# Attention on the tensor engine: the probabilities-times-values product can be issued in two column halves around the second score matmul

A Trainium2 kernel in raw Bass, reviewed for correctness before it was run.

## The reference

~~~python
import numpy as np
import jax
import jax.numpy as jnp
def _softmax(x, axis=-1):
    return jax.nn.softmax(x, axis=axis)
def _gelu(x):
    return jax.nn.gelu(x, approximate=True)
def _silu(x):
    return jax.nn.silu(x)
def _sigmoid(x):
    return jax.nn.sigmoid(x)
def _layernorm(x, axis=-1, eps=1e-05):
    m = jnp.mean(x, axis=axis, keepdims=True)
    v = jnp.var(x, axis=axis, keepdims=True)
    return (x - m) / jnp.sqrt(v + eps)
def _scatter_add(tgt, idx, src, axis=0):
    return tgt.at[idx].add(src)
def _segment_sum(src, seg, n):
    return jax.ops.segment_sum(src, seg, n)
kernel_name = 'mk_macaron_d1_jaxref_r4_e17090'
def setup_inputs(seed: int=0):
    np.random.seed(seed)
    _w = jnp.asarray
    def _L0_attn_setup():
        import jax, jax.numpy as jnp
        import numpy as np
        H = 16
        def _alibi_slopes(n):
            start = 2.0 ** (-2.0 ** (-(np.log2(n) - 3)))
            return np.array([start * start ** i for i in range(n)], dtype=np.float32)
        key = jax.random.key(seed)
        ks = jax.random.split(key, 6)
        B, L, C = (2, 512, 256)
        scale = 0.02
        return {'q': jax.random.normal(ks[0], (B, L, C), dtype=jnp.float32), 'Wq': jax.random.normal(ks[1], (C, C), dtype=jnp.float32) * scale, 'Wk': jax.random.normal(ks[2], (C, C), dtype=jnp.float32) * scale, 'Wv': jax.random.normal(ks[3], (C, C), dtype=jnp.float32) * scale, 'Wo': jax.random.normal(ks[4], (C, C), dtype=jnp.float32) * scale, 'bo': jax.random.normal(ks[5], (C,), dtype=jnp.float32) * scale}
    _L0_attn_in = _L0_attn_setup()
    def _L0_ffn_setup():
        import jax, jax.numpy as jnp
        import numpy as np
        DIM = 256
        HIDDEN = 768
        SCALE = 1.0 / 127.0
        def _dequant(w_int, dtype):
            return w_int.astype(dtype) * jnp.asarray(SCALE, dtype)
        key = jax.random.key(seed)
        k_x, k_g, k_u, k_d = jax.random.split(key, 4)
        x = jax.random.normal(k_x, (4, 512, DIM), dtype=jnp.float32)
        w_gate = jax.random.randint(k_g, (HIDDEN, DIM), -127, 128, dtype=jnp.int32)
        w_up = jax.random.randint(k_u, (HIDDEN, DIM), -127, 128, dtype=jnp.int32)
        w_down = jax.random.randint(k_d, (DIM, HIDDEN), -127, 128, dtype=jnp.int32)
        return {'x': x, 'w_gate': w_gate, 'w_up': w_up, 'w_down': w_down}
    _L0_ffn_in = _L0_ffn_setup()
    _d = {'L0_attn_q': _L0_attn_in['q'], 'L0_attn_Wq': _L0_attn_in['Wq'], 'L0_attn_Wk': _L0_attn_in['Wk'], 'L0_attn_Wv': _L0_attn_in['Wv'], 'L0_attn_Wo': _L0_attn_in['Wo'], 'L0_attn_bo': _L0_attn_in['bo'], 'L0_ffn_w_gate': _L0_ffn_in['w_gate'], 'L0_ffn_w_up': _L0_ffn_in['w_up'], 'L0_ffn_w_down': _L0_ffn_in['w_down']}
    _x0 = _d['L0_attn_q']
    _d['L0_attn_q'] = jax.random.normal(jax.random.fold_in(jax.random.key(seed), 1), (8, 512, 256), dtype=_x0.dtype)
    del _x0
    return _d
def reference(L0_attn_q, L0_attn_Wq, L0_attn_Wk, L0_attn_Wv, L0_attn_Wo, L0_attn_bo, L0_ffn_w_gate, L0_ffn_w_up, L0_ffn_w_down):
    def _L0_attn_ref(q, Wq, Wk, Wv, Wo, bo):
        import jax, jax.numpy as jnp
        import numpy as np
        H = 16
        def _alibi_slopes(n):
            start = 2.0 ** (-2.0 ** (-(np.log2(n) - 3)))
            return np.array([start * start ** i for i in range(n)], dtype=np.float32)
        B, L, C = q.shape
        D = C // H
        inv_sqrt_d = jnp.asarray(D, q.dtype) ** (-0.5)
        def proj(x, W):
            return (x @ W.T).reshape(B, L, H, D).transpose(0, 2, 1, 3)
        qh, kh, vh = (proj(q, Wq), proj(q, Wk), proj(q, Wv))
        pos = jnp.arange(L)
        rel = jnp.abs(pos[None, :] - pos[:, None]).astype(q.dtype)
        slopes = jnp.asarray(_alibi_slopes(H), dtype=q.dtype)
        bias = (-slopes)[:, None, None] * rel
        scores = jnp.einsum('bhld,bhsd->bhls', qh, kh) * inv_sqrt_d + bias[None]
        attn = jax.nn.softmax(scores, axis=-1)
        out = jnp.einsum('bhls,bhsd->bhld', attn, vh)
        out = out.transpose(0, 2, 1, 3).reshape(B, L, C)
        return out @ Wo.T + bo
    def _L0_ffn_ref(x, w_gate, w_up, w_down):
        import jax, jax.numpy as jnp
        import numpy as np
        DIM = 256
        HIDDEN = 768
        SCALE = 1.0 / 127.0
        def _dequant(w_int, dtype):
            return w_int.astype(dtype) * jnp.asarray(SCALE, dtype)
        wg = _dequant(w_gate, x.dtype)
        wu = _dequant(w_up, x.dtype)
        wd = _dequant(w_down, x.dtype)
        gate = jnp.einsum('bsd,hd->bsh', x, wg)
        up = jnp.einsum('bsd,hd->bsh', x, wu)
        h = jax.nn.silu(gate) * up
        return jnp.einsum('bsh,dh->bsd', h, wd)
    x = L0_attn_q
    x = x + 0.5 * _L0_ffn_ref(_layernorm(x, axis=-1), L0_ffn_w_gate, L0_ffn_w_up, L0_ffn_w_down)
    x = x + _L0_attn_ref(_layernorm(x, axis=-1), L0_attn_Wq, L0_attn_Wk, L0_attn_Wv, L0_attn_Wo, L0_attn_bo)
    x = x + 0.5 * _L0_ffn_ref(_layernorm(x, axis=-1), L0_ffn_w_gate, L0_ffn_w_up, L0_ffn_w_down)
    return x
_drawn_inputs = setup_inputs
def setup_inputs(seed=0):
    import zlib
    import numpy as np
    out = dict(_drawn_inputs(seed))
    spreads = {}
    factors = {'L0_attn_Wq': 35.652,
     'L0_attn_Wk': 35.332,
     'L0_attn_Wv': 34.73,
     'L0_attn_Wo': 34.803,
     'L0_attn_bo': 64.0}
    for name, (base, spread) in spreads.items():
        noise = np.random.default_rng([zlib.crc32(name.encode()), seed]).standard_normal(out[name].shape)
        drawn = base * np.exp(spread * noise) if base else spread * noise
        out[name] = jnp.asarray(drawn.astype(out[name].dtype))
    for name, factor in factors.items():
        out[name] = (out[name] * factor).astype(out[name].dtype)
    return out
~~~

## The kernel before

This version passed the check below.

Parts that the change does not touch are left out, as marked.

~~~python
from contextlib import ExitStack
import numpy as np
import concourse.bass as bass
from concourse import mybir
F32 = mybir.dt.float32
F32R = mybir.dt.float32r
I32 = mybir.dt.int32
ALU = mybir.AluOpType
ACT = mybir.ActivationFunctionType
P = 128
B, L, C = 8, 512, 256
H, D = 16, 16
FF = 768
TT = L // P
KC = C // P
FT = FF // P
QH = 4
NQ = H // QH
STEPS = 2 * TT
NSEG = 6
HALVES = (0, 43, 85)
TERMS = 3
ROW_BIAS = TERMS * D
ROW_MAX = ROW_BIAS + 2 * NSEG
ROWS = ROW_MAX + 2
GROUP = 64
NP = H // 2
CHUNKS = 2
MOVES = 16 * 2 * TERMS
DEQ = float(np.float32(1.0 / 127.0))
EXACT = 4096.0
EPS = 1e-5
MAGIC = float(0x5F3759DF)
NEWTON = 3
LINKS = 3 + 3 * NEWTON
LN_OPS = TT + TT + LINKS
# ... lines 37 to 39 left out
def head_of(n, j, i):
    return QH * n + j + 2 * i
HEADS_IN_ORDER = [head_of(n, j, i) for n in range(NQ) for j in range(2) for i in range(2)]
SLOPE_UNITS = [float(slopes()[0]), 1.0]
def tables():
# ... lines 45 to 53 left out
    qb = np.zeros((2, 2 * NSEG, NP, L), np.float32)
    for n in range(NQ):
        for j in range(2):
            for i in range(2):
# ... lines 58 to 62 left out
    for e in range(2):
        at = e * P + np.arange(P)
        far = np.abs(at - centre[half[at] // 2])
        over = (half[at][None, :] == half[at][:, None]) & (far[None, :] > far[:, None])
        excess = np.where(over, 2.0 * np.abs(at[None, :] - at[:, None]), 0.0)
        by_head = -slopes().astype(np.float64)[HEADS_IN_ORDER]
        diag[:, e] = np.exp(by_head[None, :, None] * excess[:, None, :])
    scale = np.array([D ** -0.5 / np.float32(SLOPE_UNITS[p % 2]) for p in range(P)], np.float32).reshape(P, 1)
    return {"q_bias": qb, "k_bias": kb, "diag_table": diag, "eye_table": np.eye(P, dtype=np.float32), "q_scale": scale}
FILLS = {
    (0, 1): "xt0_next", (0, 3): "xt1_next", (0, 4): "max1", (0, 5): "heads3_prev", (0, 7): "qk0_next",
    (1, 1): "turn0_prev", (1, 3): "qk1_next", (1, 4): "max2", (1, 5): "heads0", (1, 7): "qk2_next",
    (2, 1): "turn1_prev", (2, 3): "v0_next", (2, 4): "max3", (2, 5): "heads1", (2, 7): "qk3_next",
    (3, 1): "v1_next", (3, 3): "out0_prev", (3, 4): "max0_next", (3, 5): "heads2", (3, 7): "out1_prev",
}
ALL_FILLS = list(FILLS.values())
BANKS_BEFORE = {"qk0_next": 4, "qk1_next": 5, "v0_next": 4, "v1_next": 5, "qk2_next": 4, "qk3_next": 5, "max0_next": 4}
FILLS_BEFORE = list(BANKS_BEFORE)
FIRST_ROWS_AT = {2: range(0, 2), 3: range(2, TT)}
FIRST_TURN_AT = (4, 1)
FIRST_AT = {(4, 4): "qk0_next", (4, 5): "qk1_next", (5, 0): "v0_next", (5, 1): "v1_next", (5, 2): "qk2_next", (5, 3): "qk3_next"}
FIRST_MAX_AT = {(B - 3, 5): range(0, 2), (B - 2, 0): range(2, 4), (B - 2, 2): range(4, 6), (B - 2, 4): range(6, 8),
                (B - 2, 5): range(8, 10), **{(B - 1, f): range(2 * f + 10, 2 * f + 12) for f in range(FT)}}
FIRST_MAX_DOWN = {2: range(22, 24), 4: range(24, 26)}
FIRST_V = 5
LAST_BLOCKS_AT = {(2, 3): 0, (2, 6): 1, (3, 1): 2, (3, 3): 3}
APPLY_AT = {(1, 2): 0, (1, 4): 1, (1, 6): 2, (2, 2): 3}
FIRST_ROWS_C_AT = {(1, 3): 0, (1, 6): 1, (2, 3): 2, (3, 1): 3}
PLACE_AT = {(3, 4): 0, (3, 5): 1, (3, 6): 2}
DIVIDE_LATER, SPLIT_LATER = 2, 2
FIRST_FILLS = [f for f in ALL_FILLS if not f.endswith("_prev")]
LAST_FILLS = [f for f in ALL_FILLS if not f.endswith("_next") or f.startswith("xt")]
TAIL_FILLS = ["heads3_prev", "turn0_prev", "turn1_prev", "out0_prev", "out1_prev"]
TAIL_AT = {(0, 1): "heads3_prev", (1, 1): "turn0_prev", (1, 4): "turn1_prev", (2, 1): "out0_prev", (2, 4): "out1_prev"}
IN_ORDER = ([(-1, f) for f in FILLS_BEFORE] + [(0, f) for f in FIRST_FILLS] +
            [(b, f) for b in range(1, B - 1) for f in ALL_FILLS] +
            [(B - 1, f) for f in LAST_FILLS] + [(B, f) for f in TAIL_FILLS])
MAX_TILES = 2 * NQ * STEPS
MAX_LEAD = 26
def max_tiles_at(b, step):
    made = MAX_LEAD + 2 * step
    return range(made, min(made + 2, MAX_TILES) if b == B - 1 else made + 2)
SPLIT_POOL, SPLIT_DVE, HEADS, OUT = ("qk", "turn"), ("xt",), ("heads",), ("out",)
SPLIT = SPLIT_POOL + SPLIT_DVE
STAGED = SPLIT + HEADS + OUT
def count_before(b, name, kinds):
    return len([f for _, f in IN_ORDER[:IN_ORDER.index((b, name))] if f.startswith(kinds)])
def fill_no(b, name):
    return count_before(b, name, ("",))
def slot_of(b, name):
    return count_before(b, name, STAGED) % 2
def two_before(b, name):
    staged = [(c, f) for c, f in IN_ORDER if f.startswith(STAGED)]
    i = staged.index((b, name))
    return staged[i - 2] if i >= 2 else None
def build_program(nc, d_x, d_wgu, d_wdn, d_watt, d_bo, d_qb, d_kb, d_diag, d_eye, d_scale, d_out):
    d_qrows = nc.dram_tensor("q_rows_scratch", (2, 2 * NSEG, NP, L), F32).ap()
    d_krows = nc.dram_tensor("k_rows_scratch", (ROWS - ROW_BIAS, L), F32).ap()
    with ExitStack() as ctx:
        def sem(name):
            return ctx.enter_context(nc.semaphore(name))
        cursor = [-(-nc.sbuf_base // 32) * 32]
        def sb(name, shape, dt=F32, at=None):
            size = 4 * int(np.prod(shape[1:]))
            offset = cursor[0] if at is None else at
            if at is None:
                cursor[0] += -(-size // 32) * 32
            assert offset + size <= nc.sbuf_usable_end
            return nc.alloc_sbuf_tensor_at(name, shape, dt, offset=offset)
        def here():
            return cursor[0]
        x_sb = sb("x_sb", [P, B * TT * C])
        wgu_r = sb("wgu_r", [P, KC, 2 * FF], F32R, at=here())
        wgu = sb("wgu", [P, KC, 2 * FF])
        wdn_r = sb("wdn_r", [P, FT, C], F32R, at=here())
        wdn = sb("wdn", [P, FT, C])
        wqkv = sb("wqkv", [P, 2, KC, 3 * C], F32R)
        wo = sb("wo", [P, 2, KC, C], F32R)
        bo = sb("bo", [P, C])
        eye = sb("eye", [P, P])
        diag = sb("diag", [P, 2, H, P])
        q_scale = sb("q_scale", [P, 1])
        q_aug = [sb(f"q_aug{side}", [P, NP, L], F32R) for side in range(2)]
        wgu_i = sb("wgu_i", [P, KC, 2 * FF], I32, at=here())
        wdn_i = sb("wdn_i", [P, FT, C], I32, at=here() + 4 * KC * 2 * FF)
        k_aug0 = sb("k_aug0", [P, NP, L], F32R)
        v_aug = sb("v_aug", [P, TT, H, 2 * D])
        xn = sb("xn", [P, TT, C])
        xnt = sb("xnt", [P, 2, KC, L], F32R)
        row_max = sb("row_max", [P, 2, 2, 2, TT])
        max_in = sb("max_in", [P, 2, 2, 2, TT])
        den = sb("den", [P, 2, TT, QH, 1])
        stats = sb("stats", [P, 2, TT, 6])
        mean_var = sb("mean_var", [P, 2, TT, 2])
# ... lines 157 to 170 left out
        cursor[0] = own
        probs = sb("probs", [P, 2, QH, L])
        k_aug = [k_aug0, sb("k_aug1", [P, NP, L], F32R)]
        v_new = sb("v_new", [P, TT, C])
        max_row = sb("max_row", [2 * TT * QH, P], F32R)
        cursor[0] = max(here(), ffn_end)
        parts = sb("parts", [P, 2, 2, L], F32R)
        heads_t = sb("heads_t", [P, L])
        heads = sb("heads", [P, TT, C])
        att_t = sb("att_t", [P, 2, KC, L], F32R)
        stage = sb("stage", [P, 2, L])
        ps = ctx.enter_context(nc.psum_tensor("ps", [P, 8, L], F32))
        scores_at, max_at, pv, misc = 0, 4, ps[:, 6, :], 7
        gate_at, up_at, turn_at, y_at = 0, 2, 4, 6
        def first(b):
# ... lines 186 to 188 left out
        def bank_of(b, name):
            return ps[:, BANKS_BEFORE[name] if b < 0 else misc, :]
        x_in = [sem(f"x_loaded{b}") for b in range(B)]
        gu_in = [sem(f"gu_in{k}") for k in range(KC)]
# ... lines 193 to 214 left out
        st_done, exp_done, fixed = sem("st_done"), sem("exp_done"), sem("fixed")
        pv_done, heads_t_ready, den_ready, v_ready = (sem(n) for n in ("pv_done", "heads_t_ready", "den_ready", "v_ready"))
        block = ctx.enter_context(nc.Block())
        def wait(eng, s, value):
# ... lines 219 to 225 left out
        def fills_of(b):
            return FIRST_FILLS if first(b) else LAST_FILLS if last(b) else ALL_FILLS
        def x_of(b, tile, n=1):
            at = b * (TT * C) + tile * C
            return x_sb[:, bass.ds(at, n * C)]
        def fill_parts(b, name):
            base = name.split("_")[0]
            seq = b + 1 if name.endswith("_next") else b - 1 if name.endswith("_prev") else b
            return seq, base[:-1], int(base[-1])
        def hi_and_lo(name):
            base = name.split("_")[0]
            kind, part = base[:-1], int(base[-1])
            if kind == "qk":
                return parts[:, part % 2, 0, :], parts[:, part % 2, 1, :]
            to = xnt if kind == "xt" else att_t
            return to[:, 0, part, :], to[:, 1, part, :]
        @block.sync
        def _(sp):
# ... lines 244 to 267 left out
            def move_rows(b, name):
# ... lines 269 to 272 left out
                for i in range(2):
                    for term, half in enumerate((0, 0, 1) if is_k else (0, 1, 0)):
                        at = i * GROUP + term * D
                        to = (k_aug if is_k else q_aug)[seq % 2][at:at + D, pairs, :].bitcast(F32)
                        sp.dma_start(to.rearrange("p q t -> p (q t)"),
                                     parts[i * GROUP:(i + 1) * GROUP, is_k, half, :].bitcast(F32)
# ... lines 279 to 293 left out
            for b in range(B):
                move_max(b, "max1")
                if not last(b):
                    wait(sp, st_done, b * (NQ * STEPS))
                    move_rows(b, "qk0_next")
                move_max(b, "max2")
# ... lines 300 to 313 left out
        def _(pool):
            pool.wait_ge(w_seen, KC + 2)
            nc.gpsimd.partition_all_reduce(w_top[:, :], w_max[:, KC + 1:KC + 2], P, bass.bass_isa.ReduceOp.max).then_inc(w_reduced, 1)
            def lay_ones():
                pool.wait_ge(w_ready, KC + 1)
                nc.gpsimd.memset(v_aug[:], 1.0).then_inc(ones_set, 1)
                pool.wait_ge(ones_set, 1)
            def split_hidden(w, b):
# ... lines 322 to 334 left out
                if w == 0 and b == FIRST_V:
                    pool.wait_ge(drained, fill_no(-1, "v1_next") + 1)
                    for quad in range(3):
                        place_v(0, quad)
            def place_v(b, quad):
                nc.gpsimd.tensor_copy(
                    v_aug[:, :, quad * QH:(quad + 1) * QH, 0:D],
                    v_new[:, :, quad * QH * D:(quad + 1) * QH * D].rearrange("p t (g d) -> p t g d", g=QH),
                ).then_inc(v_ready, 1)
            def split(b, name):
# ... lines 345 to 360 left out
            pool.wait_ge(att_in, 16 * 2)
            def add_bo(b, tiles):
                if first(b):
                    pool.wait_ge(first_rows_ready, TT)
# ... lines 365 to 368 left out
            add_bo(0, range(TT))
            def turn(b):
                for n in range(NQ):
                    for s in range(STEPS):
                        kt, pair = s // 2, s % 2
                        g = b * (NQ * STEPS) + n * STEPS + s
                        if (n, s) == (0, 3) and not first(b):
                            pool.wait_ge(pv_done, b * (NQ * TT))
                        if (n, s) in PLACE_AT and not last(b):
                            pool.wait_ge(pv_done, b * (NQ * TT) + (PLACE_AT[n, s] + 1) * TT)
                            pool.wait_ge(drained, fill_no(b, "v1_next") + 1)
                        pool.wait_ge(exp_done, g + 1)
# ... lines 381 to 396 left out
        def _(act):
# ... lines 398 to 435 left out
            def empty(b, name):
# ... lines 437 to 449 left out
                elif kind == "v":
                    if not (isinstance(seq, int) and seq == 0):
                        act.wait_ge(v_ready, NQ * seq)
                    nc.scalar.copy(v_new[:, 2 * part:2 * part + 2, :],
                                   bank.rearrange("p (t c) -> p t c", t=2)).then_inc(drained, 1)
                elif kind == "max":
                    quad_no = seq * NQ + part
                    wait(act, max_moved, quad_no * (16 * 2))
                    nc.scalar.copy(max_row[:, :], bank[0:2 * TT * QH, 0:P]).then_inc(drained, 1)
            def round_hi(b, name):
                seq, kind, part = fill_parts(b, name)
# ... lines 461 to 473 left out
            drain(-1, "max0_next")
            def take_heads(quad_no):
                act.wait_ge(pv_done, (quad_no + 1) * TT)
                nc.scalar.copy(heads_t[:, :], pv).then_inc(heads_t_ready, 1)
            def turn(b):
                for n in range(NQ):
                    for s in range(STEPS):
# ... lines 481 to 488 left out
                        act.wait_ge(st_done, g + 1)
                        wait(act, pv_done, quad_no * TT + kt - 1)
                        at = scores_at + 2 * pair
                        nc.scalar.activation(probs[:, kt % 2, 2 * pair:2 * pair + 2, :], ps[:, at:at + 2, :],
# ... lines 493 to 503 left out
        def _(dve):
# ... lines 505 to 512 left out
            def ln_links(at, slots, which):
                these = slice(slots[0], slots[-1] + 1)
                v, y, t = var[:, these, :], rstd[:, these, :], newton[:, these, :]
                for link in which:
# ... lines 517 to 527 left out
                    else:
                        ins = nc.vector.scalar_tensor_tensor(y, t, 1.5, y, ALU.add, ALU.mult)
                    ins.then_inc(ln_step, 1)
            def ln_apply(at, b, tiles):
                for tile in tiles:
                    dve.wait_ge(ln_step, at + LINKS)
                    nc.vector.tensor_scalar(xn[:, tile, :], x_of(b, tile), mean_var[:, 0, tile, 0:1],
                                            rstd[:, 0, tile:tile + 1], ALU.subtract, ALU.mult).then_inc(xn_ready, 1)
            def keep(at, b, slot):
                for to, of in ((kept_mean, mean_var[:, slot, :, 0]), (kept_rstd, rstd[:, slot, :])):
                    dve.wait_ge(ln_step, at + LINKS)
                    nc.vector.tensor_scalar(to[:, bass.ds(b * TT, TT)], of, 1.0, None, ALU.mult).then_inc(kept, 1)
            def apply_kept(b, tiles):
                for tile in tiles:
                    dve.wait_ge(kept, 2 * (b + 1))
                    at = b * TT + tile
                    nc.vector.tensor_scalar(xn[:, tile, :], x_of(b, tile), kept_mean[:, bass.ds(at, 1)],
                                            kept_rstd[:, bass.ds(at, 1)], ALU.subtract, ALU.mult).then_inc(xn_ready, 1)
            def first_rows_kept(tiles):
                for tile in tiles:
                    dve.wait_ge(kept, 2)
# ... lines 549 to 628 left out
            def split_weights():
# ... lines 630 to 632 left out
                nc.vector.tensor_tensor(wo[:, 1, :, :], w_att[:, :, 3 * C:4 * C], wo[:, 0, :, :].bitcast(F32),
                                        ALU.subtract).then_inc(watt_ready, 1)
            def row_maxima(b, tiles):
                for tile in tiles:
                    quad, u = tile // (2 * STEPS), tile % (2 * STEPS)
# ... lines 638 to 641 left out
                    if u == 2 * STEPS - 1:
                        negate(b * NQ + quad, quad % 2)
            def negate(quad_no, slot):
                dve.wait_ge(s1_used, (quad_no + 1) * (2 * STEPS))
                m = row_max[:, slot].rearrange("p i j t -> p i (j t)")
                hi, lo = (max_in[:, :, part].rearrange("p i j t -> p i (j t)") for part in range(2))
                nc.vector.tensor_scalar(hi.bitcast(F32R), m, -1.0, None, ALU.mult).then_inc(neg_hi, 1)
                dve.wait_ge(neg_hi, quad_no + 1)
                nc.vector.scalar_tensor_tensor(lo, m, -1.0, hi, ALU.mult, ALU.subtract).then_inc(neg_ready, 1)
            dve.wait_ge(x_in[0], 16)
            for tile in range(TT):
# ... lines 653 to 656 left out
            def largest(column, weights):
                nc.vector.tensor_reduce(w_max[:, column:column + 1], weights, mybir.AxisListType.X, ALU.max,
                                        apply_absolute_value=True).then_inc(w_seen, 1)
            dve.wait_ge(gu_in[0], 16)
            largest(0, wgu_i[:, 0, :])
# ... lines 662 to 684 left out
            def split(b, name):
                hi, lo = hi_and_lo(name)
                dve.wait_ge(split_hi, count_before(b, name, SPLIT) + 1)
                nc.vector.tensor_tensor(lo, stage[:, slot_of(b, name), :], hi.bitcast(F32), ALU.subtract
                                        ).then_inc(done[SPLIT_DVE], 1)
            def divide(b, name):
                seq, kind, part = fill_parts(b, name)
                got = stage[:, slot_of(b, name), :].rearrange("p (t g d) -> p t g d", t=TT, g=QH)
                dve.wait_ge(drained, fill_no(b, name) + 1)
                nc.vector.reciprocal(den[:, part % 2, :, :, :], got[:, :, :, D:D + 1]).then_inc(den_ready, 1)
                dve.wait_ge(den_ready, seq * NQ + part + 1)
                nc.vector.tensor_tensor(
                    heads[:, :, part * QH * D:(part + 1) * QH * D].rearrange("p t (g d) -> p t g d", g=QH),
                    got[:, :, :, 0:D], den[:, part % 2, :, :, :].to_broadcast([P, TT, QH, D]), ALU.mult
                ).then_inc(done[HEADS], 1)
            def first_rows(step):
# ... lines 701 to 709 left out
                elif step == 2:
                    ln_links(at, (0,), range(4, LINKS))
                else:
                    ln_apply(at, 0, range(TT))
            def last_blocks(step):
# ... lines 715 to 722 left out
                elif step == 2:
                    ln_links(a_done + 2 * TT, (0, 1), range(2, 7))
                else:
                    ln_links(a_done + 2 * TT, (0, 1), range(7, LINKS))
                    keep(a_done + 2 * TT, B - 2, 1)
                    keep(a_done + 2 * TT, B - 1, 0)
            def turn(b):
                for n in range(NQ):
                    for s in range(STEPS):
                        tiles = max_tiles_at(b, n * STEPS + s)
                        row_maxima(b, tiles[:1])
                        name = FILLS.get((n, s - DIVIDE_LATER))
                        if name in fills_of(b) and name.startswith(HEADS):
                            divide(b, name)
                        name = FILLS.get((n, s - SPLIT_LATER))
                        if name in fills_of(b) and name.startswith(SPLIT_DVE):
                            split(b, name)
# ... lines 740 to 743 left out
                        if b + 2 == B and (n, s) in FIRST_ROWS_C_AT:
                            first_rows(FIRST_ROWS_C_AT[n, s])
                        row_maxima(b, tiles[1:])
            turns(dve, turn)
            for tile in range(TT):
                ln_stats(0, 1, tile)
# ... lines 750 to 752 left out
        def _(pe):
            def matmul(out, lhs, rhs, start, stop, **k):
                return nc.tensor.matmul(out, lhs, rhs, start=start, stop=stop, **k)
            def turn_x(w, b):
                s = ffn[w]
                pe.wait_ge(xn_ready, TT * (2 * B + b if w == 1 else b + 1))
                if w == 1:
                    wait(pe, s["xnt_ready"], 2 * b - 2)
                else:
                    wait(pe, s["xnt_ready"], 2 * b)
                for k in range(KC):
                    for t in range(TT):
                        ins = nc.tensor.transpose(ps[:, turn_at + k, t * P:(t + 1) * P],
                                                  xn[:, t, k * P:(k + 1) * P], eye[:])
                    ins.then_inc(s["turned"], 1)
            def split_products(out, lhs, lhs_at, rhs, rhs_at, halves=range(KC)):
                for k in halves:
                    for a, c in ((0, 0), (0, 1), (1, 0)):
                        ins = matmul(out, lhs[:, a, k, lhs_at], rhs[:, c, k, rhs_at], (k, a, c) == (0, 0, 0),
                                     (k, a, c) == (KC - 1, 1, 0))
                return ins
            def fill(b, name, halves=(0, 1)):
                at = fill_no(b, name)
                seq, kind, part = fill_parts(b, name)
                tiles = [t for half in halves for t in (2 * half, 2 * half + 1)]
                bank = bank_of(b, name)
                bank_tiles = bank.rearrange("p (t c) -> p t c", t=2)
                if halves[0] == 0:
                    wait(pe, drained, at if b >= 0 or kind == "max" else at - 1)
                rows_of = xnt if b >= 0 else att_t
                if kind == "xt":
                    if halves[0] == 0:
                        pe.wait_ge(xn_ready, TT * (B + seq))
                    for t in tiles:
                        ins = nc.tensor.transpose(bank[:, t * P:(t + 1) * P], xn[:, t, part * P:(part + 1) * P], eye[:])
                elif kind == "qk":
                    if name == "qk0_next":
                        if b < 0:
                            pe.wait_ge(first_split, KC)
                            pe.wait_ge(watt_ready, 2)
                        else:
                            wait_done(pe, b, "xt1_next")
                    w0 = (part % 2) * C + (part // 2) * P
                    ins = split_products(bank, wqkv, slice(w0, w0 + P), rows_of, slice(0, L), halves)
                elif kind == "v":
                    for t in halves:
                        tok = (2 * part + t) * P
                        ins = split_products(bank_tiles[:, t, :], rows_of, slice(tok, tok + P), wqkv, slice(2 * C, 3 * C))
                elif kind == "max":
                    if halves[0] == 0:
                        pe.wait_ge(neg_ready, seq * NQ + part + 1)
                        if b < 0:
                            pe.wait_ge(s1_used, FIRST_MAX_DOWN[2][0])
                    if halves[0] == 0:
                        ins = nc.tensor.transpose(bank[0:2 * TT * QH, 0:P], max_in[:].rearrange("p i o j t -> p (i o j t)"), eye[:])
                elif kind == "heads":
                    if halves[0] == 0:
                        pe.wait_ge(heads_t_ready, seq * NQ + part + 1)
                    for t in tiles:
                        ins = nc.tensor.transpose(bank[:, t * P:(t + 1) * P], heads_t[:, t * P:(t + 1) * P], eye[:])
                elif kind == "turn":
                    if halves[0] == 0:
                        wait_done(pe, *((seq, "heads1") if part == 0 else (b, "heads3_prev")))
                    for t in tiles:
                        ins = nc.tensor.transpose(bank[:, t * P:(t + 1) * P], heads[:, t, part * P:(part + 1) * P], eye[:])
                elif kind == "out":
                    if name == "out0_prev":
                        wait_done(pe, b, "turn1_prev")
                    for t in halves:
                        tok = (2 * part + t) * P
                        ins = split_products(bank_tiles[:, t, :], att_t, slice(tok, tok + P), wo, slice(0, C))
                if halves[-1] == 1 and kind != "max":
                    ins.then_inc(filled, 1)
                if halves[0] == 0 and kind == "max":
                    ins.then_inc(filled, 1)
            def scores_for_max(b, tiles):
                for tile in tiles:
                    quad, u = (tile // (2 * STEPS)) % NQ, tile % (2 * STEPS)
                    seq = b + tile // MAX_TILES
                    pair, t, rows = 2 * quad + u // STEPS, (u % STEPS) // 2, (1 - u % 2) * GROUP
                    if u == 0 and quad == 0 and seq < 2:
                        pe.wait_ge(aug_in[seq], 16 * 4)
                    if u == 0 and quad % 2 == 0:
                        for moved in rows_moved:
                            pe.wait_ge(moved, (seq * CHUNKS + quad // 2 + 1) * MOVES)
                    if seq == 0 and tile < 2:
                        pe.wait_ge(drained, fill_no(-1, "qk3_next") + 1)
# ... lines 840 to 842 left out
                    matmul(max_bank(tile), q_aug[seq % 2][rows:rows + ROW_MAX, pair, t * P:(t + 1) * P],
                           k_aug[seq % 2][rows:rows + ROW_MAX, pair, :], True, True).then_inc(s1_done, 1)
            def ffn_turn(w, b):
                s = ffn[w]
                if w == 0:
                    pe.wait_ge(s["xnt_ready"], 2 * b + 2)
                else:
                    wait(pe, s["xnt_ready"], 2 * b)
                either(lambda weights, r: gate_up(weights[0], r, w, b))
# ... lines 852 to 861 left out
            def turn_first_rows():
                pe.wait_ge(first_rows_ready, TT)
                for k in range(KC):
                    for t in range(TT):
                        ins = nc.tensor.transpose(ps[:, turn_at + k, t * P:(t + 1) * P],
                                                  heads[:, t, k * P:(k + 1) * P], eye[:])
                    ins.then_inc(first_turned, 1)
            def gate_up(weights, dtype, w, b):
                s = ffn[w]
                for f in range(FT):
                    wait(pe, s["hid_ready"], FT * b + f - 1)
                    for which, at, done in ((0, gate_at, "gate_done"), (1, up_at, "up_done")):
                        w0 = which * FF + f * P
                        for k in range(KC):
                            for part in range(2):
                                moving = xnt[:, part, k, :]
                                ins = matmul(ps[:, at + f % 2, :], weights[:, k, w0:w0 + P],
                                             moving if dtype == F32R else moving.bitcast(F32),
                                             k == 0 and part == 0, k == KC - 1 and part == 1)
                        ins.then_inc(s[done], 1)
                    if w == 1 and (b, f) in TAIL_AT:
                        wait(pe, s["y_used"], 2 * b)
                        fill(B, TAIL_AT[b, f])
                    if w == 0 and (b, f) == FIRST_TURN_AT:
                        turn_first_rows()
                    if w == 0 and (b, f) in FIRST_AT:
                        fill(-1, FIRST_AT[b, f])
                    if w == 0 and (b, f) in FIRST_MAX_AT:
                        scores_for_max(0, FIRST_MAX_AT[b, f])
            def down(weights, dtype, w, b):
                s = ffn[w]
                for f in range(FT):
                    if f == 3 and not last(b):
                        if w == 0:
                            wait(pe, drained, len([at for at in FIRST_AT if at[0] <= b]))
                            wait(pe, s1_used, sum(len(tiles) for at, tiles in FIRST_MAX_AT.items() if at[0] <= b))
                        turn_x(w, b + 1)
                    if w == 0 and last(b):
                        if f == 0:
                            fill(-1, "max0_next")
                        if f in FIRST_MAX_DOWN:
                            scores_for_max(0, FIRST_MAX_DOWN[f])
                    for part in range(2):
                        pe.wait_ge(s["hid_lo" if part else "hid_hi"], FT * b + f + 1)
                        for t in range(TT):
                            out = ps[:, y_at + t // 2, (t % 2) * C:(t % 2 + 1) * C]
                            tokens = hid_r[:, part, f, t * P:(t + 1) * P]
                            ins = matmul(out, tokens if dtype == F32R else tokens.bitcast(F32), weights[:, f, :],
                                         f == 0 and part == 0 and t % 2 == 0, f == FT - 1 and part == 1,
                                         skip_group_check=True)
                            if f == FT - 1 and part == 1 and t % 2 == 1:
                                ins.then_inc(s["y_done"], 1)
            pe.wait_ge(eye_in, 16)
            turn_x(0, 0)
            pe.wait_ge(w_ready, KC + 1)
            pe.wait_ge(beyond_ready, 1)
            general = pe.value_load(beyond[0:1, 0:1], min_val=0, max_val=1)
            turns(pe, lambda b: ffn_turn(0, b))
            def weigh_values(quad_no, quad, kt, seq):
                pe.wait_ge(fixed, quad_no * STEPS + 2 * kt + 2)
                if kt == 0:
                    pe.wait_ge(v_ready, seq * NQ + quad + 1)
                    wait(pe, heads_t_ready, quad_no)
                for g in range(QH):
                    ins = matmul(pv[32 * g:32 * g + 32, :], v_aug[:, kt, quad * QH + g, :], probs[:, kt % 2, g, :],
                                 kt == 0, kt == TT - 1, skip_group_check=True)
                ins.then_inc(pv_done, 1)
            def scores(b, n, s, i):
                kt, pair = s // 2, s % 2
                rows = slice(i * GROUP, i * GROUP + ROWS)
                return matmul(ps[:, scores_at + 2 * pair + i, :], k_aug[b % 2][rows, 2 * n + pair, kt * P:(kt + 1) * P],
                              q_aug[b % 2][rows, 2 * n + pair, :], True, True)
            def turn(b):
                for n in range(NQ):
                    for s in range(STEPS):
                        quad_no = b * NQ + n
                        g = quad_no * STEPS + s
                        if s == 0:
                            pe.wait_ge(max_moved, (quad_no + 1) * (16 * 2))
                        wait(pe, exp_done, g - 1)
                        tiles = max_tiles_at(b, n * STEPS + s)
                        name = FILLS.get((n, s))
                        scores(b, n, s, 0)
                        if not tiles:
                            scores(b, n, s, 1).then_inc(st_done, 1)
                        scores_for_max(b, tiles[:1])
                        if s % 2 == 0:
                            if name in fills_of(b):
                                fill(b, name)
                            if s >= 4:
                                weigh_values(quad_no, n, (s - 4) // 2, b)
                            elif not (first(b) and n == 0):
                                weigh_values(quad_no - 1, (n - 1) % NQ, s // 2 + 2, b)
                        elif name in fills_of(b):
                            if first(b) and (n, s) == (0, 1):
                                pe.wait_ge(ffn[0]["y_used"], 2 * B)
                            fill(b, name)
                        if tiles:
                            scores(b, n, s, 1).then_inc(st_done, 1)
                        scores_for_max(b, tiles[1:])
            for b in range(B):
                turn(b)
            for kt in range(TT - 2, TT):
                weigh_values(B * NQ - 1, NQ - 1, kt, B - 1)
            pe.wait_ge(exp_done, B * NQ * STEPS)
            turns(pe, lambda b: ffn_turn(1, b))
def kernel(**inputs):
    import concourse.bacc as bacc
    from concourse.bass_utils import run_bass_kernel_spmd
    def laid(a):
        return np.ascontiguousarray(a)
    by_row = [head_of(2 * c + q // 2, q % 2, i) * D + d
              for c in range(CHUNKS) for i in range(2) for d in range(D) for q in range(NP // CHUNKS)]
    by_head = [h * D + d for h in HEADS_IN_ORDER for d in range(D)]
    x = np.asarray(inputs["L0_attn_q"])
    arrays = {
        "x_in": laid(x.reshape(B, TT, P, C).transpose(0, 2, 1, 3)).reshape(B, P, TT * C),
        "w_gate_up": laid(np.concatenate([np.asarray(inputs["L0_ffn_w_gate"]).T,
                                          np.asarray(inputs["L0_ffn_w_up"]).T], axis=1)),
        "w_down": laid(np.asarray(inputs["L0_ffn_w_down"]).T),
        "w_att": laid(np.concatenate([np.asarray(inputs["L0_attn_Wq"]).T[:, by_row], np.asarray(inputs["L0_attn_Wk"]).T[:, by_row],
                                      np.asarray(inputs["L0_attn_Wv"]).T[:, by_head],
                                      np.asarray(inputs["L0_attn_Wo"]).T[by_head, :]], axis=1)),
        "b_out": laid(np.asarray(inputs["L0_attn_bo"]).reshape(1, C)),
        **tables(),
    }
    nc = bacc.Bacc("TRN2", target_bir_lowering=False, num_devices=1, dynamic_dma_scratch_size=4096)
    args = [nc.dram_tensor(n, a.shape, mybir.dt.from_np(a.dtype), kind="ExternalInput").ap() for n, a in arrays.items()]
    args.append(nc.dram_tensor("x_out", (B, P, TT * C), F32, kind="ExternalOutput").ap())
    build_program(nc, *args)
    out = run_bass_kernel_spmd(nc, [arrays], core_ids=[0]).results[0]["x_out"]
    return laid(out.reshape(B, P, TT, C).transpose(0, 2, 1, 3)).reshape(B, L, C)
~~~

## The change

In most even attention steps, PE issues a full 512-column product of probabilities and values before the second score matmul, so ScalarE waits for its scores. When the next step's fill is only transposes (`TURNS`), the change issues columns 0–255 before that matmul and columns 256–511 after it and after the second row-maximum tile. `st_done` then rises earlier and PE work is spread more evenly over the two steps. `pv_done` is still raised once per key tile, by the call that reaches column `L`.

~~~diff
--- before.py
+++ after.py
@@ -104,8 +104,9 @@
     return range(made, min(made + 2, MAX_TILES) if b == B - 1 else made + 2)
 SPLIT_POOL, SPLIT_DVE, HEADS, OUT = ("qk", "turn"), ("xt",), ("heads",), ("out",)
 SPLIT = SPLIT_POOL + SPLIT_DVE
 STAGED = SPLIT + HEADS + OUT
+TURNS = ("xt", "turn", "heads")
 def count_before(b, name, kinds):
     return len([f for _, f in IN_ORDER[:IN_ORDER.index((b, name))] if f.startswith(kinds)])
 def fill_no(b, name):
     return count_before(b, name, ("",))
@@ -916,17 +917,19 @@
             pe.wait_ge(w_ready, KC + 1)
             pe.wait_ge(beyond_ready, 1)
             general = pe.value_load(beyond[0:1, 0:1], min_val=0, max_val=1)
             turns(pe, lambda b: ffn_turn(0, b))
-            def weigh_values(quad_no, quad, kt, seq):
+            def weigh_values(quad_no, quad, kt, seq, cols=((0, L),)):
                 pe.wait_ge(fixed, quad_no * STEPS + 2 * kt + 2)
                 if kt == 0:
                     pe.wait_ge(v_ready, seq * NQ + quad + 1)
                     wait(pe, heads_t_ready, quad_no)
-                for g in range(QH):
-                    ins = matmul(pv[32 * g:32 * g + 32, :], v_aug[:, kt, quad * QH + g, :], probs[:, kt % 2, g, :],
-                                 kt == 0, kt == TT - 1, skip_group_check=True)
-                ins.then_inc(pv_done, 1)
+                for lo, hi in cols:
+                    for g in range(QH):
+                        ins = matmul(pv[32 * g:32 * g + 32, lo:hi], v_aug[:, kt, quad * QH + g, :],
+                                     probs[:, kt % 2, g, lo:hi], kt == 0, kt == TT - 1, skip_group_check=True)
+                if cols[-1][1] == L:
+                    ins.then_inc(pv_done, 1)
             def scores(b, n, s, i):
                 kt, pair = s // 2, s % 2
                 rows = slice(i * GROUP, i * GROUP + ROWS)
                 return matmul(ps[:, scores_at + 2 * pair + i, :], k_aug[b % 2][rows, 2 * n + pair, kt * P:(kt + 1) * P],
@@ -947,19 +950,26 @@
                         scores_for_max(b, tiles[:1])
                         if s % 2 == 0:
                             if name in fills_of(b):
                                 fill(b, name)
+                            in_halves = tiles and FILLS[n, s + 1].startswith(TURNS)
                             if s >= 4:
-                                weigh_values(quad_no, n, (s - 4) // 2, b)
+                                values = (quad_no, n, (s - 4) // 2, b)
                             elif not (first(b) and n == 0):
-                                weigh_values(quad_no - 1, (n - 1) % NQ, s // 2 + 2, b)
+                                values = (quad_no - 1, (n - 1) % NQ, s // 2 + 2, b)
+                            else:
+                                values = ()
+                            if values:
+                                weigh_values(*values, ((0, L // 2),) if in_halves else ((0, L),))
                         elif name in fills_of(b):
                             if first(b) and (n, s) == (0, 1):
                                 pe.wait_ge(ffn[0]["y_used"], 2 * B)
                             fill(b, name)
                         if tiles:
                             scores(b, n, s, 1).then_inc(st_done, 1)
                         scores_for_max(b, tiles[1:])
+                        if s % 2 == 0 and in_halves and values:
+                            weigh_values(*values, ((L // 2, L),))
             for b in range(B):
                 turn(b)
             for kt in range(TT - 2, TT):
                 weigh_values(B * NQ - 1, NQ - 1, kt, B - 1)
~~~

## The check

The check is the build for the chip, then a run in the instruction-level simulator with its race detector on. The run must end, and the outputs must be finite and agree with the reference within bounds. The ways it can end:

A. it passes
B. a data race: two accesses to the same memory (SBUF, PSUM or DRAM) that nothing orders, a PSUM bank conflict among them
C. a semaphore race: a wait that different increments can meet, or an increment or clear that is not ordered with a wait and can change what the wait sees
D. deadlock or hang: instructions wait on each other for ever, whether the build finds the cycle, the simulator stops, or the run times out
E. NaN or inf turns up in an output or on the way
F. wrong values: finite, but they differ from the reference by more than the check allows
G. a read of memory that was never written or still holds another tile's data, or an access out of bounds
H. the build refuses the kernel: no space, an operand or instruction that the hardware rules do not allow, or a check of the builder such as low-precision accumulation
I. the chip stops the program with an error

## The review, before the run

**Which steps are split.** `in_halves = tiles and FILLS[n, s + 1].startswith(TURNS)`. For even `s` the key `(n, s + 1)` always exists, so there is no KeyError.
- s=0 splits for `xt0_next`, `turn0_prev` and `turn1_prev`.
- s=2 splits only for `xt1_next` at n=0.
- s=6 never splits (`qk`, `out`).
- s=4 always splits, because `FILLS[n, 5]` is `heads3_prev`, `heads0`, `heads1`, `heads2`.
- `tiles` is empty only in batch 7 from step 19 on (26 + 2·19 = 64). There the s=4 steps of n=2 and n=3 stay whole.

**Accumulation in bank 6 (least trusted).** At s=4 the key tile is `(s - 4) // 2` = 0, so both halves carry `kt == 0` as start. Both write the same bank and the same 32-partition quadrants `pv[32 * g:32 * g + 32, lo:hi]`. The Trainium skill's PSUM page says a starting matmul clears the written-bits of its whole 2 KiB bank over the quadrants it writes, not only of its own columns. For one quadrant g:
1. s=4, first half: start, columns 0–255 written, bits set.
2. s=4, second half: start, all 512 bits cleared, columns 256–511 written and set. Columns 0–255 keep their data with bits clear.
3. s=6, kt=1, whole width, no start: columns 0–255 are overwritten, columns 256–511 accumulate.
4. kt=2 and kt=3 accumulate normally.

Queries 0–255 therefore lose keys 0–127 from both the numerator and the ones column that forms the denominator.

The older code depends on this same rule. `down` starts only at `t % 2 == 0` and lets the odd half of the bank rely on that clear. The simulator must model the bank-wide clear, or that code would have accumulated stale sums from the second batch on. The per-quadrant starts of the old `weigh_values` show that clearing is limited to the written quadrants. `skip_group_check=True` silences any group-check complaint about the second start.

**What the loss does to the numbers.** Wq and Wk have standard deviation about 0.7. After layernorm over 256 channels, q and k have about 11.4 and 11.3. A 16-term dot product times 0.25 then has a spread near 129. The subtracted maximum still covers all 512 keys. fp32 exp gives zero below about −104. With no ALiBi, a row's best key lies in tile 0 and beats every other key by more than 104 in roughly 2% of rows. Steep slopes raise this: 0.707·128 is already 90 for query 0.

Over 8·16·256 rows, hundreds should have a remaining denominator of exactly 0. `divide` has no guard: `nc.vector.reciprocal(den...)` gives inf, and the multiply forms 0·inf = NaN in `heads`. That goes through the transposes and the output projection into `x_out`. The other affected rows are finite but wrong.

**pv_done.** The first half has `cols[-1][1]` = 256 and raises nothing. The second half or a whole call raises one. The count is TT per quad, as before. PE completes in order, so the last increment also covers the first half.

**probs reuse.** ScalarE rewrites `probs[:, kt % 2]` only after `wait(act, pv_done, quad_no * TT + kt - 1)`, which now follows the second half. Safe.

**heads_t and pv.** `take_heads` waits for `(quad_no + 1) * TT`. The next quad's kt=0 waits for `heads_t_ready` before its first half. Safe.

**Deadlock.** The second half's waits were already met by the first half. Between the halves stand `scores(b, n, s, 1)` and `scores_for_max(b, tiles[1:])`. `tiles[1:]` is an odd tile, so the `u == 0` waits on moved rows never fall there. The remaining dependence is on VectorE having used earlier maxima, and that needs only earlier steps. No cycle found.

**Semaphore race.** The repeated waits are on monotone counters that have already passed. Safe.

**Control flow and shapes.** `values = ()` covers the first quad and both calls are guarded. On odd steps the short-circuit leaves stale names unread. Halves of 256 columns match between `pv` and `probs`.

Chances: A 4%, B 2%, C 1%, D 2%, E 73%, F 15%, G 1%, H 1%, I 1%.

Forecast: E

## The result

The version produced NaN or inf.

~~~text
NonfiniteError: den_70 has 1984 nonfinite elements, 6.0546875%
~~~

## The repair

A later version passed the same check. Against the failing version:

~~~diff
--- before.py
+++ after.py
@@ -920,19 +920,19 @@
             turns(pe, lambda b: ffn_turn(0, b))
             def weigh_values(quad_no, quad, kt, seq, cols=((0, L),)):
                 pe.wait_ge(fixed, quad_no * STEPS + 2 * kt + 2)
                 if kt == 0:
                     pe.wait_ge(v_ready, seq * NQ + quad + 1)
                     wait(pe, heads_t_ready, quad_no)
                 for lo, hi in cols:
                     for g in range(QH):
                         ins = matmul(pv[32 * g:32 * g + 32, lo:hi], v_aug[:, kt, quad * QH + g, :],
-                                     probs[:, kt % 2, g, lo:hi], kt == 0, kt == TT - 1, skip_group_check=True)
+                                     probs[:, kt % 2, g, lo:hi], kt == 0 and lo == 0, kt == TT - 1, skip_group_check=True)
                 if cols[-1][1] == L:
                     ins.then_inc(pv_done, 1)
             def scores(b, n, s, i):
                 kt, pair = s // 2, s % 2
                 rows = slice(i * GROUP, i * GROUP + ROWS)
                 return matmul(ps[:, scores_at + 2 * pair + i, :], k_aug[b % 2][rows, 2 * n + pair, kt * P:(kt + 1) * P],
                               q_aug[b % 2][rows, 2 * n + pair, :], True, True)
             def turn(b):
                 for n in range(NQ):
~~~

## Why

**The fault.** The change splits one product of an accumulation group into two matmuls on the same bank, and both carry the group's start flag:

`matmul(pv[32 * g:32 * g + 32, lo:hi], v_aug[:, kt, quad * QH + g, :], probs[:, kt % 2, g, lo:hi], kt == 0, kt == TT - 1, skip_group_check=True)`

Per the Trainium skill, "PSUM — Partial Sum Buffer", a start clears the written-bits of the whole 2 KiB bank in each quadrant it writes and leaves the data in place. A later matmul without a start overwrites wherever the bit is clear.

**Where it happens.** At s=4 the call passes `(s - 4) // 2` = 0, so `kt == 0`. `FILLS[n, 5]` always begins with `heads`, so `in_halves` holds whenever `tiles` is not empty. For each quadrant g:

1. First half, start: columns 0–255 are written and their bits set.
2. Second half, start: all bits of the quadrant in that bank are cleared, then columns 256–511 are written and set.
3. s=6, `kt` 1, full width, no start: columns 0–255 are overwritten and columns 256–511 accumulate.
4. `kt` 2 and 3 accumulate everywhere.

Queries 0–255 lose keys 0–127, both in the values and in the ones columns of `v_aug` that form the denominator. Splits at s=0 and s=2 carry `kt` 2 and 3, have no start and do no harm.

**From there to the message.** The exponentials are scaled for the maximum over all 512 keys. A row whose large terms all lie in tile 0 is left with a denominator of zero, or one below about 2.9e-39, whose fp32 reciprocal overflows. `divide` applies `nc.vector.reciprocal(den...)` with no guard.

The count fits this place. 1984 is 6.0546875% of 32768, which is 128·4·4·16, the size of `den[:, part % 2, :, :, :].to_broadcast([P, TT, QH, D])` in the multiply of `divide`. Divided by D=16, that is 124 nonfinite reciprocals among 2048. If all lie in the damaged half, they are 124 of 1024 rows, about 12%.

In VectorE's code order the first `divide` is `heads0` of batch 0. That quad is already split at `kt` 0, since `FILLS[0, 5]` is `heads3_prev` and `tiles` starts at 34. The test reads the table's name, not whether that fill runs in this batch.

**The repair.** One expression changes: `kt == 0` becomes `kt == 0 and lo == 0`. The first half's start has already cleared the whole bank in quadrant g. The second half therefore finds clear bits at columns 256–511, overwrites stale data there, and leaves the bits of columns 0–255 set. `kt` 1 then accumulates over all 512 columns.

Unsplit calls have `lo == 0` and start as before. This cures the lost sum and does not merely hide the nonfinite values. `TURNS`, `in_halves`, the `values` tuples and the `pv_done` condition stay as they were, and the later version passes with them.

**Not settled.** The message does not name the quad or batch, and the text shows neither the PSUM contents nor the raw denominators. That the check looked at the broadcast operand is inferred from the count.

## On a chip

Yes. By the Trainium skill's "PSUM — Partial Sum Buffer", trn2 clears the bits over the whole bank and quadrant and raises no error, so in the split quads the tile-0 sums of queries 0–255 would be lost silently, and the rows in which keys 0–127 carry weight would come out wrong. What VectorE's reciprocal returns on a chip for a zero denominator is not shown.

## The review in hindsight

The review named the cause and the letter. What decided it was following the written-bits of one quadrant through both halves of s=4 and the full-width `kt` 1, instead of treating disjoint columns as independent. It supported the bank-wide clear from the code itself, by `t % 2 == 0` in `down`.

The choice of E over F rested on finding the unguarded `reciprocal` and asking whether a denominator could vanish once keys 0–127 were gone. The figure for this, "roughly 2% of rows" without ALiBi, was stated without a derivation. If the reported count is read as a broadcast operand, the failing quad had about 12% of its damaged rows nonfinite. The review had said that steep slopes raise the share, but gave no number for a quad.

It also carried the story on to NaN in `heads` and `x_out`. The tool reported `den` first, one step earlier.

## What to carry to other kernels

When one matmul of an accumulation group is split by columns, work out the start flag again: it clears written-bits for the whole bank in the written quadrants, not only for its own columns. In each new accumulation, let only the first piece issued into that bank and quadrant start, and let the other pieces overwrite through their cleared bits; check that the pieces write disjoint columns and that no other sum is still open there. Look hard at any group marked `skip_group_check=True`. To see whether lost partial sums show as wrong values or as inf, follow them to the next division.
